# A change to a kernel

A Trainium2 kernel in raw Bass. Each change is traced through the code before it is run; then its result is given, and at the end why.

## The inputs

From the reference program:

~~~python
kernel_name = 'mk_conv_preact_d1_conv_nchw64_6bfd1a'
_drawn_inputs = setup_inputs
def setup_inputs(seed: int = 0):
    np.random.seed(seed)
    _w = jnp.asarray
    def _rec_inputs():
        import jax
        import jax.numpy as jnp
        _gk = jax.random.key(seed)
        x = -0.000125 + 0.9999 * jax.random.normal(jax.random.fold_in(_gk, 1), (32, 64, 128, 128), jnp.float32)
        return x
    x = _rec_inputs()
    def _L0_conv_setup():
        import jax, jax.numpy as jnp
        import numpy as np
        B, CIN, COUT = (32, 64, 64)
        H = W = 128
        N_HEADS = 4
        MODES_X, MODES_Y = (64, 512)
        MPX = MODES_X // N_HEADS
        MPY = MODES_Y // N_HEADS
        WY = MPY // 2 + 1
        key = jax.random.key(seed)
        k1, k2, k3 = jax.random.split(key, 3)
        x = jax.random.normal(k1, (B, CIN, H, W), dtype=jnp.float32)
        weights_real = jax.random.normal(k2, (N_HEADS, CIN, COUT, MPX, WY), dtype=jnp.float32) * 0.01
        weights_imag = jax.random.normal(k3, (N_HEADS, CIN, COUT, MPX, WY), dtype=jnp.float32) * 0.01
        bias = jnp.zeros((COUT, 1, 1), dtype=jnp.float32)
        return {'x': x, 'weights_real': weights_real, 'weights_imag': weights_imag, 'bias': bias}
    _L0_conv_all = _L0_conv_setup()
    _L0_conv_in = {k: v for k, v in _L0_conv_all.items() if k in ('weights_real', 'weights_imag', 'bias', )}
    del _L0_conv_all
    return {
        "x": x,
        "L0_conv_weights_real": _L0_conv_in["weights_real"],
        "L0_conv_weights_imag": _L0_conv_in["weights_imag"],
        "L0_conv_bias": _L0_conv_in["bias"],
    }
def setup_inputs(seed=0):
    import zlib
    import numpy as np
    out = dict(_drawn_inputs(seed))
    spreads = {'L0_conv_bias': (0.0, 0.1)}
    factors = {}
    for name, (base, spread) in spreads.items():
        noise = np.random.default_rng([zlib.crc32(name.encode()), seed]).standard_normal(out[name].shape)
        drawn = base * np.exp(spread * noise) if base else spread * noise
        out[name] = jnp.asarray(drawn.astype(out[name].dtype))
    for name, factor in factors.items():
        out[name] = (out[name] * factor).astype(out[name].dtype)
    return out
~~~

## The kernel

This version passes the check below.

~~~python
import concourse.bass as bass
from concourse import mybir
from contextlib import ExitStack
def spectral_conv_kernel(nc, x, w_real, w_imag, bias, tables, out):
    fp32 = mybir.dt.float32
    fp16 = mybir.dt.float16
    ALU = mybir.AluOpType
    ACT = mybir.ActivationFunctionType
    B, C, H, W = x.shape
    HEADS, _, CO, MX, KY = w_real.shape
    KX = HEADS * MX
    KH = KY - 1
    P = 128
    EPS = 1e-5
    XS = 4
    CH = 8
    TH = CH // 2
    UC = 2 * B // CH
    BODY1 = XS * UC
    ITER1 = C // 2 // XS
    TS = 4
    NA = 12
    LEAD = 5 * CH
    T_SCALE = 2048.0
    W_SCALE = 256.0
    KG = 4
    NG = KX // KG
    NQ = KX // 2
    BODY2 = 4
    ITER2 = NQ // BODY2
    GK = 13
    GPQ = 2 * KY // GK
    XS3 = 4
    UC3 = B // CH
    BODY3 = XS3 * UC3
    ITER3 = CO // XS3
    ctx = ExitStack()
    with ctx:
        def sem(name):
            return ctx.enter_context(nc.semaphore(name))
        f_dram = nc.dram_tensor("f_spectrum", (NG, 2, C, KH, KG * B), fp32, kind="Internal").ap()
        f64_dram = nc.dram_tensor("f_nyquist", (2, KX, C, B), fp32, kind="Internal").ap()
        g_dram = nc.dram_tensor("g_spectrum", (KX, 2, CO, B * KY), fp32, kind="Internal").ap()
        NT = tables.shape[1] // P
        tab = ctx.enter_context(nc.sbuf_tensor("tab", [P, NT, P], fp32))
        dft_h, dft_wr, dft_wi, dft_z, inv_r, inv_i, inv_w = (tab[:, n, :] for n in range(NT))
        dft_w16 = ctx.enter_context(nc.sbuf_tensor("dft_w16", [P, 2, 2, P], fp16))
        wring = ctx.enter_context(nc.sbuf_tensor("wring", [P, 2 * CO * 2 * KY], fp32))
        arena = ctx.enter_context(nc.sbuf_tensor("arena", [P, 3 * KY * KG * B + 2 * 2 * B * KY], fp32))
        bias_sb = ctx.enter_context(nc.sbuf_tensor("bias_sb", [P, CO], fp32))
        w_sb = wring[:, :].rearrange("p (s o m) -> p s o m", s=2, o=CO)
        used = 0
        def carve(n):
            nonlocal used
            used += n
            return arena[:, used - n:used]
        def pairs(t):
            return t.rearrange("p (c b) -> p c b", c=2)
        half = 2 * B * W
        x1 = [t.rearrange("p (c b w) -> p c b w", c=2, b=B)
              for t in (wring[:, 0:half], wring[:, half:2 * half], carve(half), carve(half))]
        t16 = carve(TS * CH * P).bitcast(fp16).rearrange("p (s v r k b) -> p s v r k b", s=TS, v=2, r=2, k=KX)
        f_sb = carve(2 * 2 * KX * B).rearrange("p (s c k b) -> p s c k b", s=2, c=2, k=KX)
        st = carve(2 * 2 * B * 6).rearrange("p (s c b v) -> p s c b v", s=2, c=2, b=B)
        z_sb = carve(XS * 2 * B).rearrange("p (a c b) -> p a c b", a=XS, c=2)
        zo_sb = carve(XS * 2 * B)
        msum2, qsum2, zdiff = pairs(carve(2 * B)), pairs(carve(2 * B)), pairs(carve(2 * B))
        dev = carve(4 * B).rearrange("p (c b v) -> p c b v", c=2, v=2)
        devsq = carve(4 * B).rearrange("p (c b v) -> p c b v", c=2, v=2)
        msum, qsum, sums, neg_mean, var_n, nt, nt2 = (carve(B) for _ in range(7))
        var, sd, rs0, rstd, nbias = (pairs(carve(2 * B)) for _ in range(5))
        seg_const = carve(4 * B).rearrange("p (c b v) -> p c b v", c=2, v=2)
        consts = carve(5 * B).rearrange("p (n m) -> p n m", n=5)
        fence = carve(2)
        assert used <= arena.shape[1]
        used = 0
        planes = carve(3 * KY * KG * B).rearrange("p (s y k b) -> p s y k b", s=3, y=KY, k=KG)
        g_st = carve(2 * 2 * B * KY).rearrange("p (s n y) -> p s n y", s=2, n=2 * B)
        used = 0
        g3 = carve(XS3 * B * KY).rearrange("p (s b y) -> p s b y", s=XS3, b=B)
        v_sb = carve(2 * CH * H).rearrange("p (s b h) -> p s b h", s=2, b=CH)
        x3 = wring[:, 0:XS3 * B * W].rearrange("p (s b w) -> p s b w", s=XS3, b=B)
        ps = ctx.enter_context(nc.psum_tensor("ps", [P, 8, 512], fp32))
        ps_t = [ps[:, s, :].rearrange("p (i r k) -> p i r k", r=2, k=KX) for s in range(TS)]
        ps_f = [ps[:, TS + s, :] for s in range(2)]
        ps_z = ps[:, TS + 2, 0:XS * 2 * B]
        ps_g = [ps[:, 2 * s:2 * s + 2, :].rearrange("p a (y n) -> p (a y) n", n=2 * B) for s in range(4)]
        ps_v = [ps[:, 2 * s:2 * s + 2, :].rearrange("p a (i h) -> p (a i) h", h=H) for s in range(2)]
        ps_o = [ps[:, 4 + 2 * s:6 + 2 * s, :].rearrange("p a (i h) -> p (a i) h", h=H) for s in range(2)]
        tab_loaded = sem("tab_loaded")
        bias_loaded = sem("bias_loaded")
        x1_loaded = [sem(f"x1_loaded{s}") for s in range(XS)]
        consts_ready = sem("consts_ready")
        bn_done = sem("bn_done")
        pool_step = sem("pool_step")
        var_ready = sem("var_ready")
        sd_ready = sem("sd_ready")
        rs0_ready = sem("rs0_ready")
        scale_ready = sem("scale_ready")
        zdiff_ready = sem("zdiff_ready")
        z_ready = sem("z_ready")
        split_ready = sem("split_ready")
        norm_pool = sem("norm_pool")
        norm_act = sem("norm_act")
        t_done = sem("t_done")
        t_high = sem("t_high")
        t_low = sem("t_low")
        f_done = sem("f_done")
        f_copied = sem("f_copied")
        z_done = sem("z_done")
        z_copied = sem("z_copied")
        f_stored = [sem(f"f_stored{s}") for s in range(2)]
        z_stored = sem("z_stored")
        w_loaded = [sem(f"w_loaded{s}") for s in range(2)]
        pl_loaded = [sem(f"pl_loaded{s}") for s in range(2)]
        pl_dve = sem("pl_dve")
        pl_act = sem("pl_act")
        mix_done = sem("mix_done")
        g_dve = sem("g_dve")
        g_act = sem("g_act")
        g_stored = [sem(f"g_stored{s}") for s in range(2)]
        x3_loaded = [sem(f"x3_loaded{s}") for s in range(XS3)]
        g3_loaded = [sem(f"g3_loaded{s}") for s in range(XS3)]
        v_done = sem("v_done")
        v_copied = sem("v_copied")
        o_done = sem("o_done")
        o_added = sem("o_added")
        stored = [sem(f"stored{s}") for s in range(XS3)]
        block = ctx.enter_context(nc.Block())
        def wait(e, s, value):
            if not isinstance(value, int) or value > 0:
                e.wait_ge(s, value)
        @block.sync
        def _(sp):
            def load_x1(i, j):
                for c in range(2):
                    for b in range(0, B, CH):
                        src = x[b:b + CH, bass.ds((i * XS + j) * 2 + c, 1)].rearrange("b c h w -> h (b c) w")
                        sp.dma_start(x1[j][:, c, b:b + CH], src).then_inc(x1_loaded[j], 16)
            def store_f(i, j):
                sp.wait_ge(f_copied, i * BODY1 + (j + 1) * UC)
                for r in range(2):
                    for c in range(2):
                        dst = f_dram[:, r, bass.ds((i * XS + j) * 2 + c, 1)].rearrange("g c y m -> y (g c) m")
                        src = f_sb[KH * r:KH * r + KH, j % 2, c].rearrange("p (g k) b -> p g (k b)", k=KG)
                        sp.dma_start(dst, src).then_inc(f_stored[j % 2], 16)
            def store_z(i):
                sp.wait_ge(z_copied, i + 1)
                dst = f64_dram[:, :, bass.ds(i * XS * 2, XS * 2), :].rearrange("r k c b -> (r k) c b")
                sp.dma_start(dst, zo_sb.rearrange("p (c b) -> p c b", b=B)).then_inc(z_stored, 16)
            def load_w(t_head, x0, slot):
                for r, w in enumerate((w_real, w_imag)):
                    src = w.rearrange("h i o x y -> h i o (x y)")[bass.ds(t_head, 1), :, :, bass.ds(x0 * KY, 2 * KY)]
                    sp.dma_start(w_sb[C * r:C * r + C, slot], src.rearrange("h i o m -> (h i) o m"))\
                        .then_inc(w_loaded[slot], 16)
            for j in range(XS):
                load_x1(0, j)
                if j == 0:
                    sp.dma_start(tab[:, :, :].rearrange("p t n -> p (t n)"), tables).then_inc(tab_loaded, 16)
            sp.dma_start(bias_sb[:, :], bias.rearrange("c a b -> (a b) c").broadcast_to((P, CO))).then_inc(bias_loaded, 16)
            with sp.Fori(0, ITER1 - 1) as i:
                for j in range(XS):
                    sp.wait_ge(t_done, (i * BODY1 + (j + 1) * UC) * 2)
                    load_x1(i + 1, j)
                    if j == XS - 1:
                        store_z(i)
                    store_f(i, j)
            for j in range(XS):
                if j == 1:
                    sp.wait_ge(t_done, ((ITER1 - 1) * BODY1 + 2 * UC) * 2)
                    for q in range(2):
                        load_w(0, 2 * q, q)
                store_f(ITER1 - 1, j)
            store_z(ITER1 - 1)
            for a in range(2):
                sp.wait_ge(f_stored[a], 64 * (XS // 2) * ITER1)
            sp.wait_ge(z_stored, 16 * ITER1)
            def rows(t, i, j, lo, hi):
                return t[lo:hi, bass.ds(i * XS3 + j, 1)].rearrange("b c h w -> h (b c) w")
            def load_x3(i, j):
                for b in range(0, B, CH):
                    sp.dma_start(x3[:, j, b:b + CH], rows(x, i, j, b, b + CH)).then_inc(x3_loaded[j], 16)
            def load_planes(g, s):
                dst = planes[:, 2 * s]
                for r in range(2):
                    half = dst[C * (r ^ s):C * (r ^ s) + C]
                    src = f_dram[bass.ds(g, 1), r].rearrange("g c y m -> (g c) (y m)")
                    sp.dma_start(half[:, 0:KH].rearrange("p y k b -> p (y k b)"), src).then_inc(pl_loaded[s], 16)
                    src = f64_dram[r, bass.ds(g * KG, KG)].rearrange("k c b -> c k b")
                    sp.dma_start(half[:, KH], src).then_inc(pl_loaded[s], 16)
            def store_g(i, m):
                sp.wait_ge(g_dve, (i * BODY2 + m + 1) * (GPQ // 2))
                sp.wait_ge(g_act, (i * BODY2 + m + 1) * (GPQ // 2))
                for k in range(2):
                    dst = g_dram[bass.ds((i * BODY2 + m) * 2 + k, 1)].rearrange("k r o m -> (k o) r m")
                    src = g_st[CO * k:CO * k + CO, m % 2].rearrange("p (r b) y -> p r (b y)", r=2)
                    sp.dma_start(dst, src).then_inc(g_stored[m % 2], 16)
            load_planes(0, 0)
            load_planes(1, 1)
            def mix_turn(i, m, head, x0, last):
                sp.wait_ge(mix_done, (i * BODY2 + m + 1) * GPQ)
                if not (last and m >= BODY2 - 2):
                    load_w(head, x0, m % 2)
                elif m == BODY2 - 2:
                    load_x3(0, 0)
                    load_x3(0, 1)
                if m % 2 and not last:
                    load_planes(i * 2 + 2 + m // 2, m // 2)
                store_g(i, m)
            def mix_body(i, head, half, last=False):
                for m in range(BODY2):
                    at = m + 2
                    if at < BODY2:
                        mix_turn(i, m, head, half * 2 * BODY2 + 2 * at, last)
                    elif half == 0:
                        mix_turn(i, m, head, 2 * BODY2 + 2 * (at - BODY2), last)
                    else:
                        mix_turn(i, m, head + 1, 2 * (at - BODY2), last)
            mix_body(0, 0, 0)
            mix_body(1, 0, 1)
            with sp.Fori(1, HEADS - 1) as hd:
                mix_body(hd * 2, hd, 0)
                mix_body(hd * 2 + 1, hd, 1)
            mix_body(ITER2 - 2, HEADS - 1, 0)
            mix_body(ITER2 - 1, HEADS - 1, 1, last=True)
            def load_g3(i, j):
                src = g_dram.rearrange("k r o m -> (k r) o m")[:, bass.ds(i * XS3 + j, 1)]
                sp.dma_start(g3[:, j].rearrange("p b y -> p (b y)"), src.rearrange("p o m -> p (o m)"))\
                    .then_inc(g3_loaded[j], 16)
            def store_out(i, j):
                sp.wait_ge(o_added, i * BODY3 + (j + 1) * UC3)
                sp.dma_start(rows(out, i, j, 0, B), x3[:, j]).then_inc(stored[j], 16)
            for s in range(2):
                sp.wait_ge(g_stored[s], 32 * (NQ // 2))
            for j in range(XS3):
                load_g3(0, j)
                if j % 2:
                    load_x3(0, 1 + (j + 1) // 2)
            with sp.Fori(0, ITER3 - 1) as i:
                for j in range(XS3):
                    sp.wait_ge(v_done, i * BODY3 + (j + 1) * UC3)
                    load_g3(i + 1, j)
                    store_out(i, j)
                    if j > 0:
                        sp.wait_ge(stored[j - 1], (i + 1) * 16)
                        load_x3(i + 1, j - 1)
                sp.wait_ge(stored[XS3 - 1], (i + 1) * 16)
                load_x3(i + 1, XS3 - 1)
            for j in range(XS3):
                store_out(ITER3 - 1, j)
            for j in range(XS3):
                sp.wait_ge(stored[j], 16 * ITER3)
        STEPS = 18
        STEPS1 = 13
        @block.gpsimd
        def _(pool):
            NEG_MEAN, VAR, EPSILON, HALF, THREE_HALVES = range(5)
            for n, value in enumerate((-1.0 / (4 * P), 1.0 / (2 * H * W), EPS, -0.5, 1.5)):
                nc.gpsimd.memset(consts[:, n], value)
            nc.gpsimd.memset(seg_const[:, :, :, :], float(W // 2))
            nc.gpsimd.memset(fence[:, :], 0.0).then_inc(consts_ready, 1)
            pool.wait_ge(consts_ready, 1)
            def tt(o, a, b, op):
                return nc.gpsimd.tensor_tensor(o, a, b, op)
            def stepper(u, steps):
                def then(ins):
                    steps[0] += 1
                    ins.then_inc(pool_step, 1)
                    pool.wait_ge(pool_step, u * STEPS + steps[0])
                return then
            def carry_wait():
                tt(fence[:, 0:1], fence[:, 1:2], fence[:, 1:2], ALU.add)
            def statistics(i, j):
                s, u, steps = j % 2, i * XS + j, [0]
                then = stepper(u, steps)
                me_mo = st[:, s].rearrange("p c b (e v) -> p c b e v", e=2)[:, :, :, :, 1]
                m2 = st[:, s].rearrange("p c b (e v) -> p c b e v", e=2)[:, :, :, :, 2]
                pool.wait_ge(bn_done, u + 1)
                then(tt(msum2, me_mo[:, :, :, 0], me_mo[:, :, :, 1], ALU.add))
                then(tt(msum, msum2[:, 0], msum2[:, 1], ALU.add))
                carry_wait()
                then(nc.gpsimd.partition_all_reduce(sums, msum, P, bass.bass_isa.ReduceOp.add))
                then(tt(neg_mean, sums, consts[:, NEG_MEAN], ALU.mult))
                for e in range(2):
                    for c in range(2):
                        ins = tt(dev[:, c, :, e], me_mo[:, c, :, e], neg_mean, ALU.add)
                then(ins)
                then(tt(devsq, dev, dev, ALU.mult))
                then(tt(dev, devsq, seg_const, ALU.mult))
                then(tt(devsq, dev, m2, ALU.add))
                then(tt(qsum2, devsq[:, :, :, 0], devsq[:, :, :, 1], ALU.add))
                then(tt(qsum, qsum2[:, 0], qsum2[:, 1], ALU.add))
                carry_wait()
                then(nc.gpsimd.partition_all_reduce(sums, qsum, P, bass.bass_isa.ReduceOp.add))
                then(tt(var_n, sums, consts[:, VAR], ALU.mult))
                then(tt(var[:, s], var_n, consts[:, EPSILON], ALU.add))
                nc.gpsimd.tensor_tensor(fence[:, 0:1], fence[:, 1:2], fence[:, 1:2], ALU.add).then_inc(var_ready, 1)
                assert steps[0] == STEPS1, steps
            def scales(i, j):
                s, u, steps = j % 2, i * XS + j, [STEPS1]
                then = stepper(u, steps)
                me_mo = st[:, s].rearrange("p c b (e v) -> p c b e v", e=2)[:, :, :, :, 1]
                pool.wait_ge(rs0_ready, u + 1)
                then(tt(nt, rs0[:, s], rs0[:, s], ALU.mult))
                then(tt(nt2, nt, var[:, s], ALU.mult))
                then(tt(nt, nt2, consts[:, HALF], ALU.mult))
                then(tt(nt2, nt, consts[:, THREE_HALVES], ALU.add))
                wait(pool, norm_act, u - 1)
                then(tt(rstd[:, s], nt2, rs0[:, s], ALU.mult))
                tt(nbias[:, s], neg_mean, rstd[:, s], ALU.mult).then_inc(scale_ready, 1)
                pool.wait_ge(scale_ready, u + 1)
                tt(zdiff, me_mo[:, :, :, 0], me_mo[:, :, :, 1], ALU.subtract).then_inc(zdiff_ready, 1)
                for b in range(NA, B):
                    v = x1[j][:, :, b]
                    ins = nc.gpsimd.tensor_scalar(v, v, rstd[:, s, b:b + 1], nbias[:, s, b:b + 1],
                                                  ALU.mult, ALU.add)
                ins.then_inc(norm_pool, 1)
                pool.wait_ge(zdiff_ready, u + 1)
                if j == 0:
                    wait(pool, z_done, i)
                for c in range(2):
                    ins = tt(z_sb[:, j, c], zdiff[:, c], rstd[:, s], ALU.mult)
                ins.then_inc(z_ready, 1)
                assert steps[0] == STEPS, steps
            def turn(i, j, last=False):
                scales(i, j)
                if not last:
                    statistics(*((i, j + 1) if j + 1 < XS else (i + 1, 0)))
            statistics(0, 0)
            for j in range(XS):
                turn(0, j)
            with pool.Fori(1, ITER1 - 1) as i:
                for j in range(XS):
                    turn(i, j)
            for j in range(XS):
                turn(ITER1 - 1, j, last=j == XS - 1)
        @block.vector
        def _(dve):
            def after(i, j, n):
                return (i, j + n) if j + n < XS else (i + 1, j + n - XS)
            def stats(i, j, lo, hi):
                if lo == 0:
                    dve.wait_ge(x1_loaded[j], (i + 1) * 16 * UC)
                    wait(dve, z_ready, i * XS + j - 1)
                for n in range(lo, hi):
                    ins = nc.vector.bn_stats(st[:, j % 2, n // B, n % B], x1[j][:, n // B, n % B])
                if hi == 2 * B:
                    ins.then_inc(bn_done, 1)
            def reciprocal(i, j):
                dve.wait_ge(sd_ready, i * XS + j + 1)
                nc.vector.reciprocal(rs0[:, j % 2], sd[:, j % 2]).then_inc(rs0_ready, 1)
            def low_part(i, hh):
                dve.wait_ge(t_high, i * BODY1 * 2 + hh + 1)
                b0 = hh % 2 * TH
                dst = t16[:, hh // 2 % TS, :, :, :, b0:b0 + TH].rearrange("p v r k b -> p v b r k")
                nc.vector.tensor_tensor(dst[:, 1], ps_t[hh % TS], dst[:, 0], ALU.subtract).then_inc(t_low, 1)
            def turn(i, j, left=XS):
                for n in range(UC):
                    for h in range(2):
                        low_part(i, (j * UC + n) * 2 + h)
                        if n == 0 and h == 0 and left > 1:
                            reciprocal(*after(i, j, 1))
                        at = n * CH + h * TH
                        if at < LEAD:
                            if left > 2:
                                lo = 2 * B - LEAD + at
                                stats(*after(i, j, 2), lo, lo + TH)
                        elif left > 3:
                            stats(*after(i, j, 3), at - LEAD, at - LEAD + TH)
            dve.wait_ge(tab_loaded, 16)
            for r, t in enumerate((dft_wr, dft_wi)):
                nc.vector.tensor_copy(dft_w16[:, r, 0], t).then_inc(split_ready, 1)
                dve.wait_ge(split_ready, 2 * r + 1)
                nc.vector.tensor_tensor(dft_w16[:, r, 1], t, dft_w16[:, r, 0], ALU.subtract).then_inc(split_ready, 1)
            stats(0, 0, 0, 2 * B)
            reciprocal(0, 0)
            stats(0, 1, 0, 2 * B)
            stats(0, 2, 0, 2 * B - LEAD)
            for j in range(XS):
                turn(0, j)
            with dve.Fori(1, ITER1 - 1) as i:
                for j in range(XS):
                    turn(i, j)
            for j in range(XS):
                turn(ITER1 - 1, j, left=XS - j)
            def build(i, m):
                s, k = m // 2, 2 * (m % 2)
                if m % 2 == 0:
                    dve.wait_ge(pl_loaded[s], (i + 1) * 64)
                wait(dve, mix_done, (i * BODY2 + m - 1) * GPQ)
                a = planes[0:C, 1, :, k:k + 2]
                b = planes[C:P, 2 * s, :, k:k + 2]
                ins = nc.vector.tensor_copy(a, b)
                if s == 0:
                    ins = nc.vector.tensor_scalar(b, b, -1.0, None, ALU.mult)
                ins.then_inc(pl_dve, 1)
            def copy_groups(i, m):
                wait(dve, g_stored[m % 2], i * 64 + (m // 2) * 32)
                for n in range(0, GPQ, 2):
                    k, y = n // (GPQ // 2), n % (GPQ // 2) * GK
                    dve.wait_ge(mix_done, (i * BODY2 + m) * GPQ + n + 1)
                    src = ps_g[(m * GPQ + n) % 4][C * k:C * k + C, 0:GK]
                    dst = g_st[C * k:C * k + C, m % 2, :, y:y + GK].rearrange("p n y -> p y n")
                    nc.vector.tensor_copy(dst, src).then_inc(g_dve, 1)
            def mix_turn(i, m, last=False):
                if not last:
                    build(*((i, m + 1) if m + 1 < BODY2 else (i + 1, 0)))
                copy_groups(i, m)
            build(0, 0)
            for m in range(BODY2):
                mix_turn(0, m)
            with dve.Fori(1, ITER2 - 1) as i:
                for m in range(BODY2):
                    mix_turn(i, m)
            for m in range(BODY2):
                mix_turn(ITER2 - 1, m, m == BODY2 - 1)
            def add_x(i, n):
                j, b0 = n // UC3, n % UC3 * CH
                if n % UC3 == 0:
                    dve.wait_ge(x3_loaded[j], (i + 1) * 16 * UC3)
                dve.wait_ge(o_done, i * BODY3 + n + 1)
                v = x3[:, j, b0:b0 + CH]
                nc.vector.scalar_tensor_tensor(out=v, in0=ps_o[n % 2], scalar=bias_sb[:, bass.ds(i * XS3 + j, 1)],
                                               in1=v, op0=ALU.add, op1=ALU.add).then_inc(o_added, 1)
            dve.wait_ge(bias_loaded, 16)
            with dve.Fori(0, ITER3) as i:
                for n in range(BODY3):
                    add_x(i, n)
        @block.scalar
        def _(act):
            def root(i, j):
                act.wait_ge(var_ready, i * XS + j + 1)
                nc.scalar.activation(sd[:, j % 2], var[:, j % 2], ACT.Sqrt).then_inc(sd_ready, 1)
            def normalise(i, j, lo, hi):
                if lo == 0:
                    act.wait_ge(scale_ready, i * XS + j + 1)
                for b in range(lo, hi):
                    v = x1[j][:, :, b]
                    ins = nc.scalar.activation(v, v, ACT.Identity, bias=nbias[:, j % 2, b:b + 1],
                                               scale=rstd[:, j % 2, b:b + 1])
                if hi == NA:
                    ins.then_inc(norm_act, 1)
            def high_part(i, hh):
                act.wait_ge(t_done, i * BODY1 * 2 + hh + 1)
                m, h = hh // 2, hh % 2
                if h == 0:
                    wait(act, f_done, i * BODY1 + m + 1 - TS)
                dst = t16[:, m % TS, 0, :, :, h * TH:h * TH + TH].rearrange("p r k b -> p b r k")
                nc.scalar.activation(dst, ps_t[hh % TS], ACT.Copy).then_inc(t_high, 1)
            def copy_f(i, m):
                j, n = m // UC, m % UC
                if n == 0:
                    wait(act, f_stored[j % 2], (i * (XS // 2) + j // 2) * 64)
                act.wait_ge(f_done, i * BODY1 + m + 1)
                c, b0 = n // (UC // 2), n % (UC // 2) * CH
                src = ps_f[m % 2].rearrange("p (k b) -> p k b", b=CH)
                nc.scalar.activation(f_sb[:, j % 2, c, :, b0:b0 + CH], src, ACT.Copy,
                                     scale=1.0 / (T_SCALE * W_SCALE)).then_inc(f_copied, 1)
            def copy_z(i):
                act.wait_ge(z_done, i + 1)
                wait(act, z_stored, i * 16)
                nc.scalar.activation(zo_sb, ps_z, ACT.Copy).then_inc(z_copied, 1)
            NORM = [0, 0, 2, 4, 6, 8, 10, 12, NA]
            F_LAG = 3
            def turn(i, j, first=False, left=XS):
                nxt = (i, j + 1) if j + 1 < XS else (i + 1, 0)
                if left > 1:
                    root(*nxt)
                for n in range(UC):
                    m = j * UC + n
                    high_part(i, 2 * m)
                    high_part(i, 2 * m + 1)
                    if left > 1 and NORM[n + 1] > NORM[n]:
                        normalise(*nxt, NORM[n], NORM[n + 1])
                    if m >= F_LAG:
                        copy_f(i, m - F_LAG)
                    elif not first:
                        copy_f(i - 1, BODY1 + m - F_LAG)
                    if m == BODY1 - 1:
                        copy_z(i)
            root(0, 0)
            normalise(0, 0, 0, NA)
            for j in range(XS):
                turn(0, j, first=True)
            with act.Fori(1, ITER1 - 1) as i:
                for j in range(XS):
                    turn(i, j)
            for j in range(XS):
                turn(ITER1 - 1, j, left=XS - j)
            for m in range(BODY1 - F_LAG, BODY1):
                copy_f(ITER1 - 1, m)
            def build(i, m):
                s, k = m // 2, 2 * (m % 2)
                if m % 2 == 0:
                    act.wait_ge(pl_loaded[s], (i + 1) * 64)
                wait(act, mix_done, (i * BODY2 + m - 1) * GPQ)
                nc.scalar.activation(planes[C:P, 1, :, k:k + 2], planes[0:C, 2 * s, :, k:k + 2], ACT.Copy,
                                     scale=-1.0 if s else 1.0).then_inc(pl_act, 1)
            def copy_groups(i, m):
                wait(act, g_stored[m % 2], i * 64 + (m // 2) * 32)
                for n in range(1, GPQ, 2):
                    k, y = n // (GPQ // 2), n % (GPQ // 2) * GK
                    act.wait_ge(mix_done, (i * BODY2 + m) * GPQ + n + 1)
                    src = ps_g[(m * GPQ + n) % 4][C * k:C * k + C, 0:GK]
                    dst = g_st[C * k:C * k + C, m % 2, :, y:y + GK].rearrange("p n y -> p y n")
                    nc.scalar.activation(dst, src, ACT.Copy).then_inc(g_act, 1)
            def mix_turn(i, m, last=False):
                if not last:
                    build(*((i, m + 1) if m + 1 < BODY2 else (i + 1, 0)))
                copy_groups(i, m)
            build(0, 0)
            for m in range(BODY2):
                mix_turn(0, m)
            with act.Fori(1, ITER2 - 1) as i:
                for m in range(BODY2):
                    mix_turn(i, m)
            for m in range(BODY2):
                mix_turn(ITER2 - 1, m, m == BODY2 - 1)
            def copy_v(i, n):
                act.wait_ge(v_done, i * BODY3 + n + 1)
                wait(act, o_done, i * BODY3 + n - 1)
                nc.scalar.activation(v_sb[:, n % 2], ps_v[n % 2], ACT.Copy).then_inc(v_copied, 1)
            for n in range(BODY3):
                copy_v(0, n)
            with act.Fori(1, ITER3) as i:
                for n in range(BODY3):
                    copy_v(i, n)
        @block.tensor
        def _(pe):
            def dft_rows(i, m):
                j, n = m // UC, m % UC
                if n == 0:
                    pe.wait_ge(norm_pool, i * XS + j + 1)
                    pe.wait_ge(norm_act, i * XS + j + 1)
                c, b0 = n // (UC // 2), n % (UC // 2) * CH
                for h in range(2):
                    wait(pe, t_low, (i * BODY1 + m) * 2 + h + 1 - TS)
                    for b in range(TH):
                        ins = nc.tensor.matmul(ps_t[(2 * m + h) % TS][:, b].rearrange("p r k -> p (r k)"),
                                               x1[j][:, c, b0 + h * TH + b], dft_h, start=True, stop=True)
                    ins.then_inc(t_done, 1)
            def dft_cols(i, m):
                pe.wait_ge(t_low, (i * BODY1 + m) * 2 + 2)
                wait(pe, f_copied, i * BODY1 + m - 1)
                terms = [(r, a, b) for r in range(2) for a, b in ((0, 0), (1, 0), (0, 1))]
                for n, (r, a, b) in enumerate(terms):
                    ins = nc.tensor.matmul(ps_f[m % 2], dft_w16[:, r, a],
                                           t16[:, m % TS, b, r].rearrange("p k b -> p (k b)"),
                                           start=(n == 0), stop=(n == len(terms) - 1))
                ins.then_inc(f_done, 1)
            def dft_nyquist(i):
                pe.wait_ge(z_ready, (i + 1) * XS)
                wait(pe, z_copied, i)
                nc.tensor.matmul(ps_z, dft_z, z_sb.rearrange("p a c b -> p (a c b)"),
                                 start=True, stop=True).then_inc(z_done, 1)
            LAG = 2
            def body(i, first):
                for m in range(BODY1):
                    if m == (XS - 1) * UC + 1:
                        dft_nyquist(i)
                    dft_rows(i, m)
                    if m >= LAG:
                        dft_cols(i, m - LAG)
                    elif not first:
                        dft_cols(i - 1, BODY1 + m - LAG)
            pe.wait_ge(tab_loaded, 16)
            pe.wait_ge(split_ready, 4)
            body(0, True)
            with pe.Fori(1, ITER1) as i:
                body(i, False)
            for m in range(BODY1 - LAG, BODY1):
                dft_cols(ITER1 - 1, m)
            pe.wait_ge(f_copied, ITER1 * BODY1)
            pe.wait_ge(z_copied, ITER1)
            def mix_pair(i, m):
                s = m // 2
                pe.wait_ge(w_loaded[m % 2], i * 64 + (m // 2 + 1) * 32)
                pe.wait_ge(pl_dve, i * BODY2 + m + 1)
                pe.wait_ge(pl_act, i * BODY2 + m + 1)
                for n in range(GPQ):
                    seen = (m * GPQ + n) // 2 - 1
                    wait(pe, g_dve if n % 2 == 0 else g_act, i * (BODY2 * GPQ // 2) + seen)
                    k, y0 = n // (GPQ // 2), n % (GPQ // 2) * GK
                    for y in range(GK):
                        ins = nc.tensor.matmul(ps_g[(m * GPQ + n) % 4][C * k:C * k + C, y],
                                               w_sb[:, m % 2, :, k * KY + y0 + y],
                                               planes[:, s:s + 2, y0 + y, 2 * (m % 2) + k, :],
                                               start=True, stop=True)
                    ins.then_inc(mix_done, 1)
            for m in range(BODY2):
                mix_pair(0, m)
            with pe.Fori(1, ITER2) as i:
                for m in range(BODY2):
                    mix_pair(i, m)
            pe.wait_ge(g_dve, NQ * GPQ // 2)
            pe.wait_ge(g_act, NQ * GPQ // 2)
            def inverse_rows(i, n):
                j, b0 = n // UC3, n % UC3 * CH
                if n % UC3 == 0:
                    pe.wait_ge(g3_loaded[j], i * 16 + 16)
                wait(pe, v_copied, i * BODY3 + n - 1)
                for c in range(CH):
                    for r, t in enumerate((inv_r, inv_i)):
                        ins = nc.tensor.matmul(ps_v[n % 2][KH * r:KH * r + KH, c], g3[:, j, b0 + c, r:r + KH], t,
                                               start=True, stop=True)
                ins.then_inc(v_done, 1)
            def inverse_cols(i, n):
                pe.wait_ge(v_copied, i * BODY3 + n + 1)
                wait(pe, o_added, i * BODY3 + n - 1)
                for c in range(CH):
                    ins = nc.tensor.matmul(ps_o[n % 2][:, c], v_sb[:, n % 2, c], inv_w, start=True, stop=True)
                ins.then_inc(o_done, 1)
            def inverse_body(i, first):
                for n in range(BODY3):
                    inverse_rows(i, n)
                    if n:
                        inverse_cols(i, n - 1)
                    elif not first:
                        inverse_cols(i - 1, BODY3 - 1)
            inverse_body(0, True)
            with pe.Fori(1, ITER3) as i:
                inverse_body(i, False)
            inverse_cols(ITER3 - 1, BODY3 - 1)
def dft_tables(n, kx, ky):
    import numpy as np
    a = 2 * np.pi / n
    p = np.arange(n)[:, None]
    k = np.arange(kx)[None, :]
    c, s = np.cos(a * p * k), np.sin(a * p * k)
    dft_h = np.concatenate([c, -s], 1) / n * 2048
    dft_wr = np.concatenate([c, -s], 1) * 256
    dft_wi = np.concatenate([s, c], 1) * 256
    dft_z = np.concatenate([s, c], 1) / n * (n // 2)
    h = np.arange(n)[None, :]
    kk = np.arange(kx)[:, None]
    c, s = np.cos(a * kk * h), np.sin(a * kk * h)
    inv_r = np.stack([c, -s], 1).reshape(2 * kx, n)
    inv_i = np.stack([s, c], 1).reshape(2 * kx, n)
    y = np.arange(ky)[:, None]
    cy, sy = np.cos(a * y * h), np.sin(a * y * h)
    weight = np.where((y == 0) | (y == ky - 1), 1.0, 2.0) / n
    inv_w = np.concatenate([(weight * cy)[:ky - 1], (-weight * sy)[1:ky - 1], (weight * cy)[ky - 1:]], 0)
    return np.ascontiguousarray(np.concatenate([dft_h, dft_wr, dft_wi, dft_z, inv_r, inv_i, inv_w], 1), np.float32)
_INS = ["x", "L0_conv_weights_real", "L0_conv_weights_imag", "L0_conv_bias"]
def kernel(**inputs):
    import numpy as _np
    import concourse.bacc as _bacc
    from concourse import mybir as _mybir
    from concourse.bass_utils import run_bass_kernel_spmd as _run
    nc = _bacc.Bacc("TRN2", target_bir_lowering=False, num_devices=1)
    arrays, args = {}, []
    for name in _INS:
        arrays[f"in_{name}_dram"] = _np.ascontiguousarray(inputs[name])
    n = inputs["x"].shape[-1]
    arrays["in_tables_dram"] = dft_tables(n, n // 2, n // 2 + 1)
    for name, a in arrays.items():
        args.append(nc.dram_tensor(name, a.shape, _mybir.dt.from_np(a.dtype), kind="ExternalInput").ap())
    shape = tuple(inputs["x"].shape)
    args.append(nc.dram_tensor("out_0_dram", shape, _mybir.dt.float32, kind="ExternalOutput").ap())
    spectral_conv_kernel(nc, *args)
    r = _run(nc, [arrays], core_ids=[0])
    return r.results[0]["out_0_dram"]
~~~

## The check

Each version is built for the chip and then run in the instruction-level simulator with its race detector on. The run must end, and the outputs must be finite and agree with the reference within bounds. A version can fail by a data race, a semaphore race, a deadlock, NaN or inf, wrong values, a read of memory that it has not written, or a refusal by the build. The simulator fills memory that was never written with NaN and refuses most reads of bytes that still belong to an earlier tile.

## Change 1, to the kernel above

~~~diff
--- before.py
+++ after.py
@@ -30,10 +30,15 @@
     ITER2 = NQ // BODY2
     GK = 13
     GPQ = 2 * KY // GK
+    WP = 4
     XS3 = 4
     UC3 = B // CH
     BODY3 = XS3 * UC3
     ITER3 = CO // XS3
+    V_TOP = 32768.0
+    V_PER_W = float(C * H * W) ** 0.5 * float(2 * C * KX) ** 0.5
+    V_PER_BIAS = float(W)
+    TINY = 1e-30
     ctx = ExitStack()
     with ctx:
         def sem(name):
@@ -47,7 +52,12 @@
         dft_w16 = ctx.enter_context(nc.sbuf_tensor("dft_w16", [P, 2, 2, P], fp16))
         wring = ctx.enter_context(nc.sbuf_tensor("wring", [P, 2 * CO * 2 * KY], fp32))
         arena = ctx.enter_context(nc.sbuf_tensor("arena", [P, 3 * KY * KG * B + 2 * 2 * B * KY], fp32))
-        bias_sb = ctx.enter_context(nc.sbuf_tensor("bias_sb", [P, CO], fp32))
+        inv_w16 = ctx.enter_context(nc.sbuf_tensor("inv_w16", [P, 2, P], fp16))
+        small = ctx.enter_context(nc.sbuf_tensor("small", [P, 2 * BODY2 * WP + 10], fp32))
+        w_max, w_run = small[:, 0:BODY2 * WP], small[:, BODY2 * WP:2 * BODY2 * WP]
+        own_max, all_max, bias_col, bias_w, bound, bound_rec, v_scale, v_unscale = (
+            small[:, 2 * BODY2 * WP + a:2 * BODY2 * WP + b]
+            for a, b in ((0, 2), (2, 4), (4, 5), (5, 6), (6, 7), (7, 8), (8, 9), (9, 10)))
         w_sb = wring[:, :].rearrange("p (s o m) -> p s o m", s=2, o=CO)
         used = 0
         def carve(n):
@@ -78,7 +88,7 @@
         g_st = carve(2 * 2 * B * KY).rearrange("p (s n y) -> p s n y", s=2, n=2 * B)
         used = 0
         g3 = carve(XS3 * B * KY).rearrange("p (s b y) -> p s b y", s=XS3, b=B)
-        v_sb = carve(2 * CH * H).rearrange("p (s b h) -> p s b h", s=2, b=CH)
+        v16 = carve(2 * CH * H).bitcast(fp16).rearrange("p (s v b h) -> p s v b h", s=2, v=2, b=CH)
         x3 = wring[:, 0:XS3 * B * W].rearrange("p (s b w) -> p s b w", s=XS3, b=B)
         ps = ctx.enter_context(nc.psum_tensor("ps", [P, 8, 512], fp32))
         ps_t = [ps[:, s, :].rearrange("p (i r k) -> p i r k", r=2, k=KX) for s in range(TS)]
@@ -88,7 +98,9 @@
         ps_v = [ps[:, 2 * s:2 * s + 2, :].rearrange("p a (i h) -> p (a i) h", h=H) for s in range(2)]
         ps_o = [ps[:, 4 + 2 * s:6 + 2 * s, :].rearrange("p a (i h) -> p (a i) h", h=H) for s in range(2)]
         tab_loaded = sem("tab_loaded")
+        bias_zeroed = sem("bias_zeroed")
         bias_loaded = sem("bias_loaded")
+        bias_ready = sem("bias_ready")
         x1_loaded = [sem(f"x1_loaded{s}") for s in range(XS)]
         consts_ready = sem("consts_ready")
         bn_done = sem("bn_done")
@@ -116,13 +128,20 @@
         pl_dve = sem("pl_dve")
         pl_act = sem("pl_act")
         mix_done = sem("mix_done")
+        w_seen = sem("w_seen")
+        w_run_ready = sem("w_run_ready")
+        own_max_ready = sem("own_max_ready")
+        all_max_ready = sem("all_max_ready")
+        scale_step = sem("scale_step")
+        bias_added = sem("bias_added")
         g_dve = sem("g_dve")
         g_act = sem("g_act")
         g_stored = [sem(f"g_stored{s}") for s in range(2)]
         x3_loaded = [sem(f"x3_loaded{s}") for s in range(XS3)]
         g3_loaded = [sem(f"g3_loaded{s}") for s in range(XS3)]
         v_done = sem("v_done")
-        v_copied = sem("v_copied")
+        v_high = sem("v_high")
+        v_low = sem("v_low")
         o_done = sem("o_done")
         o_added = sem("o_added")
         stored = [sem(f"stored{s}") for s in range(XS3)]
@@ -157,7 +176,8 @@
                 load_x1(0, j)
                 if j == 0:
                     sp.dma_start(tab[:, :, :].rearrange("p t n -> p (t n)"), tables).then_inc(tab_loaded, 16)
-            sp.dma_start(bias_sb[:, :], bias.rearrange("c a b -> (a b) c").broadcast_to((P, CO))).then_inc(bias_loaded, 16)
+            sp.wait_ge(bias_zeroed, 1)
+            sp.dma_start(bias_col[0:CO], bias.rearrange("c a b -> c (a b)")).then_inc(bias_loaded, 16)
             with sp.Fori(0, ITER1 - 1) as i:
                 for j in range(XS):
                     sp.wait_ge(t_done, (i * BODY1 + (j + 1) * UC) * 2)
@@ -191,6 +211,8 @@
             def store_g(i, m):
                 sp.wait_ge(g_dve, (i * BODY2 + m + 1) * (GPQ // 2))
                 sp.wait_ge(g_act, (i * BODY2 + m + 1) * (GPQ // 2))
+                if isinstance(i, int) and i == 0 and m == 0:
+                    sp.wait_ge(bias_added, 1)
                 for k in range(2):
                     dst = g_dram[bass.ds((i * BODY2 + m) * 2 + k, 1)].rearrange("k r o m -> (k o) r m")
                     src = g_st[CO * k:CO * k + CO, m % 2].rearrange("p (r b) y -> p r (b y)", r=2)
@@ -246,10 +268,14 @@
                         load_x3(i + 1, j - 1)
                 sp.wait_ge(stored[XS3 - 1], (i + 1) * 16)
                 load_x3(i + 1, XS3 - 1)
+            for j in range(XS3 - 1):
+                store_out(ITER3 - 1, j)
+            for n in range(UC3):
+                sp.wait_ge(o_added, ITER3 * BODY3 - UC3 + n + 1)
+                sp.dma_start(rows(out, ITER3 - 1, XS3 - 1, n * CH, n * CH + CH),
+                             x3[:, XS3 - 1, n * CH:n * CH + CH]).then_inc(stored[XS3 - 1], 16)
             for j in range(XS3):
-                store_out(ITER3 - 1, j)
-            for j in range(XS3):
-                sp.wait_ge(stored[j], 16 * ITER3)
+                sp.wait_ge(stored[j], 16 * (ITER3 if j < XS3 - 1 else ITER3 - 1 + UC3))
         STEPS = 18
         STEPS1 = 13
         @block.gpsimd
@@ -334,6 +360,8 @@
                     turn(i, j)
             for j in range(XS):
                 turn(ITER1 - 1, j, last=j == XS - 1)
+            pool.wait_ge(own_max_ready, 2)
+            nc.gpsimd.partition_all_reduce(all_max, own_max, P, bass.bass_isa.ReduceOp.max).then_inc(all_max_ready, 1)
         @block.vector
         def _(dve):
             def after(i, j, n):
@@ -367,11 +395,15 @@
                                 stats(*after(i, j, 2), lo, lo + TH)
                         elif left > 3:
                             stats(*after(i, j, 3), at - LEAD, at - LEAD + TH)
+            nc.vector.memset(bias_col, 0.0).then_inc(bias_zeroed, 1)
             dve.wait_ge(tab_loaded, 16)
             for r, t in enumerate((dft_wr, dft_wi)):
                 nc.vector.tensor_copy(dft_w16[:, r, 0], t).then_inc(split_ready, 1)
                 dve.wait_ge(split_ready, 2 * r + 1)
                 nc.vector.tensor_tensor(dft_w16[:, r, 1], t, dft_w16[:, r, 0], ALU.subtract).then_inc(split_ready, 1)
+            nc.vector.tensor_copy(inv_w16[:, 0], inv_w).then_inc(split_ready, 1)
+            dve.wait_ge(split_ready, 5)
+            nc.vector.tensor_tensor(inv_w16[:, 1], inv_w, inv_w16[:, 0], ALU.subtract).then_inc(split_ready, 1)
             stats(0, 0, 0, 2 * B)
             reciprocal(0, 0)
             stats(0, 1, 0, 2 * B)
@@ -394,6 +426,19 @@
                 if s == 0:
                     ins = nc.vector.tensor_scalar(b, b, -1.0, None, ALU.mult)
                 ins.then_inc(pl_dve, 1)
+            def weight_max(i, m, n):
+                if n == 0:
+                    dve.wait_ge(w_loaded[m % 2], i * 64 + (m // 2 + 1) * 32)
+                if n == 0 and m == 0:
+                    dve.wait_ge(w_run_ready, i + 1)
+                piece = w_sb[:, m % 2, n * CO // WP:(n + 1) * CO // WP]
+                at = m * WP + n
+                nc.vector.tensor_reduce(w_max[:, at:at + 1], piece, mybir.AxisListType.XY, ALU.max,
+                                        apply_absolute_value=True).then_inc(w_seen, 1)
+            def keep_max(i):
+                dve.wait_ge(w_seen, i * BODY2 * WP)
+                dve.wait_ge(w_run_ready, i)
+                nc.vector.tensor_tensor(w_run, w_run, w_max, ALU.max).then_inc(w_run_ready, 1)
             def copy_groups(i, m):
                 wait(dve, g_stored[m % 2], i * 64 + (m // 2) * 32)
                 for n in range(0, GPQ, 2):
@@ -402,30 +447,72 @@
                     src = ps_g[(m * GPQ + n) % 4][C * k:C * k + C, 0:GK]
                     dst = g_st[C * k:C * k + C, m % 2, :, y:y + GK].rearrange("p n y -> p y n")
                     nc.vector.tensor_copy(dst, src).then_inc(g_dve, 1)
+                    if n // 2 < WP:
+                        weight_max(i, m, n // 2)
             def mix_turn(i, m, last=False):
                 if not last:
                     build(*((i, m + 1) if m + 1 < BODY2 else (i + 1, 0)))
                 copy_groups(i, m)
+            nc.vector.memset(w_run, 0.0).then_inc(w_run_ready, 1)
+            dve.wait_ge(bias_loaded, 16)
+            nc.vector.tensor_scalar(bias_w, bias_col, float(W), None, ALU.mult).then_inc(bias_ready, 1)
             build(0, 0)
             for m in range(BODY2):
                 mix_turn(0, m)
+                if m == 0:
+                    dve.wait_ge(g_dve, 1)
+                    dve.wait_ge(bias_ready, 1)
+                    dc = g_st[0:CO, 0, 0:B, 0]
+                    nc.vector.tensor_scalar(dc, dc, bias_w[0:CO], None, ALU.add).then_inc(bias_added, 1)
             with dve.Fori(1, ITER2 - 1) as i:
+                keep_max(i)
                 for m in range(BODY2):
                     mix_turn(i, m)
+            keep_max(ITER2 - 1)
             for m in range(BODY2):
                 mix_turn(ITER2 - 1, m, m == BODY2 - 1)
+            keep_max(ITER2)
+            dve.wait_ge(w_run_ready, ITER2 + 1)
+            nc.vector.tensor_reduce(own_max[:, 0:1], w_run, mybir.AxisListType.X, ALU.max).then_inc(own_max_ready, 1)
+            nc.vector.tensor_reduce(own_max[:, 1:2], bias_col, mybir.AxisListType.X, ALU.max,
+                                    apply_absolute_value=True).then_inc(own_max_ready, 1)
+            dve.wait_ge(all_max_ready, 1)
+            nc.vector.tensor_scalar(bound, all_max[:, 1:2], V_PER_BIAS, TINY, ALU.mult, ALU.add)\
+                .then_inc(scale_step, 1)
+            dve.wait_ge(scale_step, 1)
+            nc.vector.scalar_tensor_tensor(out=bound_rec, in0=all_max[:, 0:1], scalar=V_PER_W, in1=bound,
+                                           op0=ALU.mult, op1=ALU.add).then_inc(scale_step, 1)
+            dve.wait_ge(scale_step, 2)
+            nc.vector.tensor_scalar(v_unscale, bound_rec, 1.0 / (V_TOP * W_SCALE * W), None, ALU.mult)\
+                .then_inc(scale_step, 1)
+            nc.vector.reciprocal(bound, bound_rec).then_inc(scale_step, 1)
+            dve.wait_ge(scale_step, 4)
+            nc.vector.tensor_scalar(v_scale, bound, V_TOP, None, ALU.mult).then_inc(scale_step, 1)
+            dve.wait_ge(scale_step, 5)
+            def low_v(i, n):
+                dve.wait_ge(v_high, i * BODY3 + n + 1)
+                nc.vector.scalar_tensor_tensor(out=v16[:, n % 2, 1], in0=ps_v[n % 2], scalar=v_scale,
+                                               in1=v16[:, n % 2, 0], op0=ALU.mult, op1=ALU.subtract)\
+                    .then_inc(v_low, 1)
             def add_x(i, n):
                 j, b0 = n // UC3, n % UC3 * CH
                 if n % UC3 == 0:
                     dve.wait_ge(x3_loaded[j], (i + 1) * 16 * UC3)
                 dve.wait_ge(o_done, i * BODY3 + n + 1)
                 v = x3[:, j, b0:b0 + CH]
-                nc.vector.scalar_tensor_tensor(out=v, in0=ps_o[n % 2], scalar=bias_sb[:, bass.ds(i * XS3 + j, 1)],
-                                               in1=v, op0=ALU.add, op1=ALU.add).then_inc(o_added, 1)
-            dve.wait_ge(bias_loaded, 16)
-            with dve.Fori(0, ITER3) as i:
+                nc.vector.scalar_tensor_tensor(out=v, in0=ps_o[n % 2], scalar=v_unscale, in1=v,
+                                               op0=ALU.mult, op1=ALU.add).then_inc(o_added, 1)
+            def out_body(i, first):
                 for n in range(BODY3):
-                    add_x(i, n)
+                    low_v(i, n)
+                    if n:
+                        add_x(i, n - 1)
+                    elif not first:
+                        add_x(i - 1, BODY3 - 1)
+            out_body(0, True)
+            with dve.Fori(1, ITER3) as i:
+                out_body(i, False)
+            add_x(ITER3 - 1, BODY3 - 1)
         @block.scalar
         def _(act):
             def root(i, j):
@@ -516,15 +603,16 @@
                     mix_turn(i, m)
             for m in range(BODY2):
                 mix_turn(ITER2 - 1, m, m == BODY2 - 1)
-            def copy_v(i, n):
+            def high_v(i, n):
                 act.wait_ge(v_done, i * BODY3 + n + 1)
                 wait(act, o_done, i * BODY3 + n - 1)
-                nc.scalar.activation(v_sb[:, n % 2], ps_v[n % 2], ACT.Copy).then_inc(v_copied, 1)
+                nc.scalar.activation(v16[:, n % 2, 0], ps_v[n % 2], ACT.Copy, scale=v_scale).then_inc(v_high, 1)
+            act.wait_ge(scale_step, 5)
             for n in range(BODY3):
-                copy_v(0, n)
+                high_v(0, n)
             with act.Fori(1, ITER3) as i:
                 for n in range(BODY3):
-                    copy_v(i, n)
+                    high_v(i, n)
         @block.tensor
         def _(pe):
             def dft_rows(i, m):
@@ -564,7 +652,7 @@
                     elif not first:
                         dft_cols(i - 1, BODY1 + m - LAG)
             pe.wait_ge(tab_loaded, 16)
-            pe.wait_ge(split_ready, 4)
+            pe.wait_ge(split_ready, 6)
             body(0, True)
             with pe.Fori(1, ITER1) as i:
                 body(i, False)
@@ -581,6 +669,8 @@
                     seen = (m * GPQ + n) // 2 - 1
                     wait(pe, g_dve if n % 2 == 0 else g_act, i * (BODY2 * GPQ // 2) + seen)
                     k, y0 = n // (GPQ // 2), n % (GPQ // 2) * GK
+                    if n == GPQ - 1:
+                        pe.wait_ge(w_seen, (i * BODY2 + m + 1) * WP)
                     for y in range(GK):
                         ins = nc.tensor.matmul(ps_g[(m * GPQ + n) % 4][C * k:C * k + C, y],
                                                w_sb[:, m % 2, :, k * KY + y0 + y],
@@ -598,17 +688,19 @@
                 j, b0 = n // UC3, n % UC3 * CH
                 if n % UC3 == 0:
                     pe.wait_ge(g3_loaded[j], i * 16 + 16)
-                wait(pe, v_copied, i * BODY3 + n - 1)
+                wait(pe, v_low, i * BODY3 + n - 1)
                 for c in range(CH):
                     for r, t in enumerate((inv_r, inv_i)):
                         ins = nc.tensor.matmul(ps_v[n % 2][KH * r:KH * r + KH, c], g3[:, j, b0 + c, r:r + KH], t,
                                                start=True, stop=True)
                 ins.then_inc(v_done, 1)
             def inverse_cols(i, n):
-                pe.wait_ge(v_copied, i * BODY3 + n + 1)
+                pe.wait_ge(v_low, i * BODY3 + n + 1)
                 wait(pe, o_added, i * BODY3 + n - 1)
                 for c in range(CH):
-                    ins = nc.tensor.matmul(ps_o[n % 2][:, c], v_sb[:, n % 2, c], inv_w, start=True, stop=True)
+                    for t, (a, b) in enumerate(((0, 0), (0, 1), (1, 0))):
+                        ins = nc.tensor.matmul(ps_o[n % 2][:, c], v16[:, n % 2, a, c], inv_w16[:, b],
+                                               start=(t == 0), stop=(t == 2))
                 ins.then_inc(o_done, 1)
             def inverse_body(i, first):
                 for n in range(BODY3):
@@ -638,7 +730,7 @@
     inv_i = np.stack([s, c], 1).reshape(2 * kx, n)
     y = np.arange(ky)[:, None]
     cy, sy = np.cos(a * y * h), np.sin(a * y * h)
-    weight = np.where((y == 0) | (y == ky - 1), 1.0, 2.0) / n
+    weight = np.where((y == 0) | (y == ky - 1), 1.0, 2.0) * 256
     inv_w = np.concatenate([(weight * cy)[:ky - 1], (-weight * sy)[1:ky - 1], (weight * cy)[ky - 1:]], 0)
     return np.ascontiguousarray(np.concatenate([dft_h, dft_wr, dft_wi, dft_z, inv_r, inv_i, inv_w], 1), np.float32)
 _INS = ["x", "L0_conv_weights_real", "L0_conv_weights_imag", "L0_conv_bias"]
~~~

### Trace

**1. Hunks in order.**
- Constants: `WP = 4`, `V_TOP`, `V_PER_W`, `V_PER_BIAS`, `TINY`.
- `bias_sb` replaced by `inv_w16` (fp16 [128,2,128]) and `small` [128,42].
- `v_sb` becomes `v16`, same bytes.
- New semaphores; `v_copied` becomes `v_high`, `v_low`.
- SP: bias DMA into `bias_col[0:CO]`; `bias_added` wait in the first `store_g`; last store split in four.
- Pool: max all-reduce `own_max` to `all_max`.
- DVE: memset of `bias_col`, split of `inv_w`, `weight_max`, `keep_max`, bias added into `g_st`, scale chain, `low_v`, lagged `add_x`.
- ACT: `high_v` with `scale=v_scale`.
- PE: `split_ready` 6, `w_seen` wait, `v_low` waits, three-term accumulation into `ps_o`.
- `inv_w` scaled by 256 instead of 1/n.

**2. Numbers.** KX=64, KY=65, GPQ=10, BODY2=4, ITER2=8, UC3=4, BODY3=16, ITER3=16. `small` holds 16+16 columns, then offsets 0..10: 42 in all. SBUF total per partition: tab 3584, dft_w16 1024, wring 66560, arena 33280×4=133120, inv_w16 512, small 168: 204968 bytes, about 200 KiB, against roughly 208 KiB. Growth is 424 bytes. `v16`: 2048 fp32 = 4096 fp16 = 2·2·8·128.

**3. Bias load.** The memset raises `bias_zeroed`; SP waits 1 before the DMA into partitions 0..63. Partitions 64..127 keep the zeros. DVE waits `bias_loaded` 16 before writing `bias_w`, and `bias_ready` 1 before using it as a pointer scalar. The memset is DVE's first instruction, so SP cannot stall. `split_ready` reaches 4 after the loop, 5 after the copy, 6 after the subtract; PE waits 6.

**4. Weight slot.** Can `load_w` overwrite a slot that `weight_max` reads? For turn t=4i+m, SP waits `mix_done >= (t+1)*10`. The last group n=9 is issued after `pe.wait_ge(w_seen, (t+1)*WP)`. DVE raises `w_seen` after copies n=0,2,4,6: four per turn, so 4, 8, …, 128. The overwrite follows all four reads. The same wait covers `load_x3(0,0)`, `(0,1)` at t=30: they write wring columns 0..8192, inside slot 0 (8320 columns), the slot of m=2. Slot 1 is overwritten after the `g_stored` waits, which follow `g_act` of group 9. Could `w_loaded` be met early? DVE waits i·64+(m//2+1)·32 (32 at t=0), and the next load into that slot needs DVE's own `w_seen`, so the count is stable.

**5. Deadlock in the mix.** PE at n=9 needs the reduce after copy n=6, which needs `mix_done >= 10t+7`, already issued. `build` of turn t+1 waits `mix_done >= 10t`, met. `w_run_ready`: memset 1, `keep_max(i)` makes i+1, `weight_max(i,0,0)` waits i+1; `keep_max(8)` gives 9, matching the wait `ITER2 + 1`. `keep_max(i)` waits `w_seen >= 16i`, so all 16 columns of `w_max` are written first; the rewrite of columns by later reduces follows the wait on i+1. No cycle appears.

**6. Bias into `g_st`.** `dc = g_st[0:64, 0, 0:32, 0]` is k=0, real part, y=0, written by copy n=0 on DVE; `dve.wait_ge(g_dve, 1)` orders the read, and only DVE raises that semaphore. ACT's copies write y≥13 on partitions 0..63 (n=1,3) or partitions 64..127, so no element is shared. `store_g(0,0)` runs with python i=0 and waits `bias_added`. The next write to slot 0 (m=2) waits `g_stored[0] >= 32`. Value: the kx=0 row of `inv_r` is 1; the DC row of `inv_w` is 256; `v_scale·v_unscale = 1/(256·128)`. Then 128·bias·256/(256·128) = bias. The main term gets 256/(256·128) = 1/n, the old weight.

**7. Scale chain.** `own_max` columns are written by two reduces; Pool waits 2; DVE waits `all_max_ready`. `bound` step 1, `bound_rec` step 2 after wait 1, then steps 3 and 4 after wait 2, wait 4, step 5, wait 5. `reciprocal` rewrites `bound` after the wait 2 that covers its earlier reader. ACT waits 5. What orders the all-reduce itself against the wait? The passing code puts `carry_wait()` before each `partition_all_reduce`, and the new call has none. The printed `pool.wait_ge(own_max_ready, 2)` stands directly before it on the same queue. The body of `partition_all_reduce` is not printed, and the Trainium skill does not say how a wait attaches to it. On the printed lines the read is ordered; the missing carrier remains a risk of refusal or race.

**8. fp16 range.** V_PER_W = 1024·90.5 ≈ 92700; max|w| ≈ 0.055 gives about 5100, bias adds about 35; `v_scale` ≈ 6.4. With forward factor 1/n, F has spread near 1, G near √128·0.01 ≈ 0.11, v near 1 to 2, plus up to 35 at DC. Scaled values stay in the hundreds, far under 65504. The low part keeps about 22 bits overall; `inv_w` peaks at 512.

**9. PSUM in the last stage.** `ps_v[n%2]` is banks 0-1 or 2-3. ACT reads after `v_done`, DVE after `v_high` (ACT complete), PE rewrites at n+2 after `v_low >= n+1`. No two engines share a bank without such an order. `v16` high slot is rewritten at n after `o_done >= n-1`, which follows `v_low >= n-1`; the low slot write follows `v_high`, hence the same wait. `ps_o` reuse waits `o_added >= n-1`. Order: DVE low(0), low(1), add(0); PE rows(0), rows(1), cols(0), rows(2), cols(1). cols(2) needs `o_added >= 1`, issued after low(1). At the trip edge add(i-1,15) follows low(i,0), needing rows(i,0) and `g3_loaded[0]`, which SP issued after `v_done >= 16(i-1)+4`, ahead of any wait on that add. SP's `store_out(i,3)` needs add(i,15), after low(i+1,0), whose `g3` load came at j=0. The final add stands after the loop.

**10. Accumulation groups.** Four c groups share a bank. The Trainium skill, "PSUM — Partial Sum Buffer", states that `first_mm` clears bits over the bank but not data, and matmuls complete in program order. Each group's three matmuls finish before the next `start=True`, so finished sums stay intact. Both operands are fp16; DVE takes one PSUM tensor per instruction.

**11. Final stores.** `o_added` waits 253..256 cover n=12..15, slot j=3. `stored[3]` ends at 16·15+64 = 304 = 16·19; the others at 256. No threshold lies inside the four in-flight stores.

**12. Weighing.** No fault is certain. Counts, orderings and scales agree. The riskiest new access is the weight slot overwrite, closed by `pe.wait_ge(w_seen, ...)`; the open risk is the all-reduce without `carry_wait()`, ordered on paper by `pool.wait_ge(own_max_ready, 2)`. The version is expected to pass.

Verdict before the run: it passes the check (chance of passing: 66 in 100).

### Result

The version passed the check.

## Why change 1 passed

A near version failed with a data race:

~~~text
RaceCondition: Single-core race (core 0)
WRITE(small) without proper synchronization with prior op READ(small) which is DVE instruction #2647, but this WRITE is only synchronized with DVE instructions through #2645.
Prior Instruction I-3659 : DVE TensorTensor wait:S[w_run_ready]>=R[DVE_DVE___fori_3648_i_snap_3651] out=[dt.float32@small_set+16:[[42, 128], [1, 16]]] in=[dt.float32@small_set+16:[[42, 128], [1, 16]], dt.float32@small_set:[[42, 128], [1, 16]]] op=AluOpType.max  update:S[w_run_ready]++1
[cut]
~~~

From that version to this one:

~~~diff
--- before.py
+++ after.py
@@ -430,4 +430,6 @@
                 if n == 0:
                     dve.wait_ge(w_loaded[m % 2], i * 64 + (m // 2 + 1) * 32)
+                if n == 0 and m == 0:
+                    dve.wait_ge(w_run_ready, i + 1)
                 piece = w_sb[:, m % 2, n * CO // WP:(n + 1) * CO // WP]
                 at = m * WP + n
~~~

The new running maximum reuses `w_max` on every trip. `keep_max(i)` reads all 16 columns through `tensor_tensor(w_run, w_run, w_max, ALU.max)`, and the first `tensor_reduce` of trip i then rewrites column 0 on the same engine. The line that orders them is `dve.wait_ge(w_run_ready, i + 1)` under `n == 0 and m == 0`. The memset raises the count to 1 and `keep_max(i)` to i+1, so the wait passes only once that read has completed. The trip's other 15 reduces stand behind it in the DVE queue.

The near version lacks those two lines. Its message names prior instruction I-3659, a `max` that reads `small_set` (`w_max`) and `small_set+16` (`w_run`) and updates `w_run_ready`: this is `keep_max` inside the loop. The writer is cut off. The repair adds a wait only in front of the reduce into `w_max[:, 0:1]` and passes, so the writer is that reduce or one queued behind it. The message says that the write was synchronized only through DVE #2645, short of the read at #2647; which earlier wait (`w_seen`, `w_loaded` or `mix_done`) reached that far is not printed.

The rule comes from the message: this write after a read on one engine needed a semaphore edge, and queue order was not accepted for it. The rule is not shown for every such pair: `build` runs `nc.vector.tensor_copy(a, b)` and then rewrites `b` with `nc.vector.tensor_scalar(b, b, -1.0, None, ALU.mult)` with no wait between them, and it passes; the printed lines do not say what the detector distinguishes. The Trainium skill, "VectorE: DVE Perf Modes", measures stale data for same-engine read-after-write only. Whether the near version would corrupt data on a chip is not run.

The other exposed place, SP reloading a weight slot that `weight_max` reads, is closed by `pe.wait_ge(w_seen, (i * BODY2 + m + 1) * WP)`.

The trace in hindsight. Step 5 decided it: it counted `w_run_ready` from 1 to 9 and noted that the rewrite of `w_max` "follows the wait on i+1", the line whose absence raced in the near version. Step 12 ranked the weight-slot overwrite and the all-reduce above that access. Step 7 rested on the unprinted body of `partition_all_reduce`; the result shows that the build and the race detector accept the call without `carry_wait()`, and its behaviour on a chip is not run. Step 8 rested on estimated magnitudes; finite outputs within bounds settle the fp16 range for these inputs.

To carry over. When a change adds a scratch buffer that one DVE instruction reads and a later DVE instruction rewrites on each loop trip, check that a wait that covers the reader at that trip's count (here on the reader's semaphore), or an explicit drain, stands before the first rewrite; this race detector did not accept queue order for such a pair here.
